# A change to a kernel

A Trainium2 kernel in raw Bass. Each change is traced through the code before it is run; then its result is given, and at the end why.

## The inputs

From the reference program:

~~~python
kernel_name = 'mk_sandwich_d1_jaxref_r2_2c6d74'
_drawn_inputs = setup_inputs
def setup_inputs(seed: int=0):
    np.random.seed(seed)
    _w = jnp.asarray
    def _L0_attn_setup():
        import jax, jax.numpy as jnp
        import numpy as np
        NUM_HEADS = 16
        key = jax.random.key(seed)
        ks = jax.random.split(key, 9)
        B, S, D = (2, 1024, 1024)
        scale = 1.0 / np.sqrt(D).astype(np.float32)
        x = jax.random.normal(ks[0], (B, S, D), jnp.float32)
        wq = jax.random.normal(ks[1], (D, D), jnp.float32) * scale
        wk = jax.random.normal(ks[2], (D, D), jnp.float32) * scale
        wv = jax.random.normal(ks[3], (D, D), jnp.float32) * scale
        wo = jax.random.normal(ks[4], (D, D), jnp.float32) * scale
        bq = jax.random.normal(ks[5], (D,), jnp.float32) * 0.02
        bk = jax.random.normal(ks[6], (D,), jnp.float32) * 0.02
        bv = jax.random.normal(ks[7], (D,), jnp.float32) * 0.02
        bo = jax.random.normal(ks[8], (D,), jnp.float32) * 0.02
        return {'x': x, 'wq': wq, 'bq': bq, 'wk': wk, 'bk': bk, 'wv': wv, 'bv': bv, 'wo': wo, 'bo': bo}
    _L0_attn_in = _L0_attn_setup()
    def _L0_ffn_setup():
        import jax, jax.numpy as jnp
        import numpy as np
        B, T, D = (4, 512, 1024)
        N, S, H = (8, 8, 8)
        ETA = 1.0
        key = jax.random.key(seed)
        ks = jax.random.split(key, 9)
        return {'x': jax.random.normal(ks[0], (B, T, D), jnp.float32), 'select_weight': jax.random.normal(ks[1], (N, D, S), jnp.float32) / D, 'select_mean_diff': jax.random.normal(ks[2], (N, D), jnp.float32) / D, 'imp_center': jax.random.normal(ks[3], (N,), jnp.float32), 'imp_slope': jax.random.normal(ks[4], (N,), jnp.float32) * 5.0, 'lora_update': jax.random.normal(ks[5], (N, D, H), jnp.float32) * 0.02, 'lora_degen': jax.random.normal(ks[6], (N, D, H), jnp.float32) * 0.02, 'bias_w': jax.random.normal(ks[7], (N, D), jnp.float32) * 0.02, 'debias_w': jax.random.normal(ks[8], (N, D), jnp.float32) * 0.02}
    _L0_ffn_in = _L0_ffn_setup()
    _d = {'L0_attn_x': _L0_attn_in['x'], 'L0_attn_wq': _L0_attn_in['wq'], 'L0_attn_bq': _L0_attn_in['bq'], 'L0_attn_wk': _L0_attn_in['wk'], 'L0_attn_bk': _L0_attn_in['bk'], 'L0_attn_wv': _L0_attn_in['wv'], 'L0_attn_bv': _L0_attn_in['bv'], 'L0_attn_wo': _L0_attn_in['wo'], 'L0_attn_bo': _L0_attn_in['bo'], 'L0_ffn_select_weight': _L0_ffn_in['select_weight'], 'L0_ffn_select_mean_diff': _L0_ffn_in['select_mean_diff'], 'L0_ffn_imp_center': _L0_ffn_in['imp_center'], 'L0_ffn_imp_slope': _L0_ffn_in['imp_slope'], 'L0_ffn_lora_update': _L0_ffn_in['lora_update'], 'L0_ffn_lora_degen': _L0_ffn_in['lora_degen'], 'L0_ffn_bias_w': _L0_ffn_in['bias_w'], 'L0_ffn_debias_w': _L0_ffn_in['debias_w']}
    _x0 = _d['L0_attn_x']
    _d['L0_attn_x'] = jax.random.normal(jax.random.fold_in(jax.random.key(seed), 1), (2, 2048, 1024), dtype=_x0.dtype)
    del _x0
    return _d
def setup_inputs(seed=0):
    import zlib
    import numpy as np
    out = dict(_drawn_inputs(seed))
    spreads = {}
    factors = {'L0_attn_bq': 4.513, 'L0_attn_bk': 8.0, 'L0_ffn_debias_w': 5.239}
    for name, (base, spread) in spreads.items():
        noise = np.random.default_rng([zlib.crc32(name.encode()), seed]).standard_normal(out[name].shape)
        drawn = base * np.exp(spread * noise) if base else spread * noise
        out[name] = jnp.asarray(drawn.astype(out[name].dtype))
    for name, factor in factors.items():
        out[name] = (out[name] * factor).astype(out[name].dtype)
    return out
~~~

## The kernel

This version passes the check below. Parts that the changes do not touch are left out, as marked.

~~~python
import math
from collections import namedtuple
from contextlib import ExitStack
import concourse.bass as bass
from concourse import mybir
ALU = mybir.AluOpType
ACT = mybir.ActivationFunctionType
F32 = mybir.dt.float32
F16 = mybir.dt.float16
AX_X = mybir.AxisListType.X
P = 128
B, S, D, H = 2, 2048, 1024, 16
HD = D // H
BH = B * H
KT = D // P
# ... lines 16 to 21 left out
X_SCALE, W_SCALE, QKV_SCALE, P_SCALE = 2.0 ** 4, 2.0 ** 8, 2.0 ** 3, 2.0 ** 8
LOG_P_SCALE = math.log(P_SCALE)
PROJ_UNSCALE = QKV_SCALE / (X_SCALE * W_SCALE)
SOFTMAX_SCALE = HD ** -0.5 / QKV_SCALE ** 2
OUT_UNSCALE = 1.0 / (QKV_SCALE * W_SCALE)
FFN_SCALE = 2.0 ** 12
# ... lines 28 to 31 left out
W_COLS = KT * P + P
# ... lines 33 to 59 left out
P_BLOCKS, HL_BLOCKS, PT_BLOCKS, T_RING = 24, 40, 40, 16
TASK_BLOCKS = [step.blocks for p in range(PAIRS) for step in steps_of(p) for h in range(2)]
def ring(capacity):
    at, before, live, pos = [], [], [], 0
    for n, nb in enumerate(TASK_BLOCKS):
        pos = 0 if pos + nb > capacity else pos
        before.append([m for m in live if at[m] < pos + nb and pos < at[m] + TASK_BLOCKS[m]])
# ... lines 67 to 73 left out
N_UNIT = 12
UNITS = {"start": [(m, c) for c in range(4) for m in "vkq"],
# ... lines 76 to 88 left out
order_of = lambda p: UNITS["start" if p == 0 else KIND.get(p - 1, "mid")]
WHICH = {"q": 0, "k": 1, "v": 2}
# ... lines 91 to 96 left out
units_of = lambda p: min(p + 1, PAIRS - 1)
SPLITS = {"mid": {2: "q", 5: "k", 14: "v"}, "pre": {2: "q", 13: "k", 16: "v"}, "turn": {2: "q", 13: "k", 16: "v"}}
SPLITS["first"] = {1: "v", 4: "q", 7: "k", 14: "v"}
SPLITS["prelast"], SPLITS["last"] = {2: "q"}, {}
last_step = lambda kind, m: max(i for i, (u, part, n) in enumerate(UNIT_AT[kind]) if UNITS[kind][u][0] == m)
assert all(last_step(kind, m) < i for kind in ("mid", "pre", "turn") for i, m in SPLITS[kind].items() if m != "q")
LN_TILES = S // P
NORM_STEPS = {tile: [divmod(7 * tile + i, NSTEP) for i in (2, 4, 6)] for tile in range(LN_TILES)}
def norm_tiles(p, i, part):
    return [tile for tile, at in NORM_STEPS.items() if at[part] == (p, i)]
TURN_CHUNKS = [0, 1, 3, 2]
# ... lines 108 to 114 stand in the diff
LAST_CHUNK = N_UNIT - 3
X_RING = 8
def units_ending(kind, i):
    return [u for u, part, n in UNIT_AT[kind][i:i + 1] if part == n - 1] if i >= 0 else []
def attend_phase(nc, x, w_pairs, mask_in, xn_scratch, o_scratch, arena, fin):
    with ExitStack() as ctx:
        sb = lambda name, shape, dt: ctx.enter_context(nc.sbuf_tensor(name, shape, dt))
        sem = lambda name: ctx.enter_context(nc.semaphore(name))
        xt = arena[:].rearrange("p (l k n) -> p l k n", l=2, k=KT)
        w_raw = sb("w_raw", [P, W_COLS], F32)
        w = fin["w_qkv"]
        bias_cols = sb("bias_cols", [P, 2], F32)
        bv_row = sb("bv_row", [P, P], F32)
        full = [sb(f"full{i}", [P, 512], F32) for i in range(2)]
        nat = [sb(f"nat{i}", [P, 4, S], F16) for i in range(2)]
        v = [sb(f"v{i}", [P, QT, 2, 2, HD + 2], F16) for i in range(2)]
        probs = sb("probs", [P, P_BLOCKS * P], F32)
        hl = sb("hl", [P, 2 * HL_BLOCKS * P], F16)
        pt = sb("pt", [P, 2 * PT_BLOCKS, P], F16)
# ... lines 134 to 142 left out
        o_hl = sb("o_hl", [P, 2, 4, 2, 2 * HD], F16)
# ... lines 144 to 151 left out
        odd_mean = sb("odd_mean", [P, 1], F32)
# ... lines 153 to 161 left out
        xn_stored = sem("xn_stored")
        x_loaded = [sem(f"x_loaded{i}") for i in range(X_RING + 1)]
        stats_done = sem("stats_done_a")
        moments_done = sem("moments_done_a")
        odd_mean_done = sem("odd_mean_done")
        odd_square_done = sem("odd_square_done")
        first_ps_done = sem("first_ps_done")
        var_done = sem("var_done_a")
        rstd_done = sem("rstd_done_a")
        x_norm_done = sem("x_norm_done")
        xn_hi_done = sem("xn_hi_done")
# ... lines 173 to 178 stand in the diff
        full_done = sem("full_done")
        unit_hi_done = sem("unit_hi_done")
        unit_lo_done = sem("unit_lo_done")
        s_done = sem("s_done")
        mask_done = sem("mask_done")
        max_done = sem("max_done")
        bias_done = sem("bias_done")
        exp_done = sem("exp_done")
        p_hi_done = sem("p_hi_done")
        p_lo_done = sem("p_lo_done")
        pt_done = [sem(f"pt_done{i}") for i in range(T_RING)]
# ... lines 190 to 207 left out
        ffn_hi_done = sem("ffn_hi_done")
        wo_sum_done = sem("wo_sum_done")
        wo_mean_done = sem("wo_mean_done")
        wo_centered = sem("wo_centered")
        wo_hi_done = sem("wo_hi_done")
        wo_lo_done = sem("wo_lo_done")
        wo_lo_late = sem("wo_lo_late")
        x_view = x.rearrange("(b t p) d -> b t p d", b=B, p=P)
        v_left = v[PAIRS % 2][:].rearrange("p t l h f -> p (t l h f)")
        wo_raw = ([nat[PAIRS % 2][:, k, :].bitcast(F32) for k in range(4)]
# ... lines 218 to 223 stand in the diff
            for p in range(PAIRS):
                body(p, KIND.get(p, "mid"))
        def step_of(p, i, kind):
            if i + LAG < NSTEP:
                return p, i + LAG
            return None if kind == "last" else (p + 1, i + LAG - NSTEP)
        def weight_at(p, m):
            return 3 * p + ({"k": 1, "v": 2, "q": 3} if p else {"v": 1, "k": 2, "q": 3})[m]
        def next_split(p, i):
            p, i = divmod(p * NSTEP + i, NSTEP)
            kind = KIND.get(p, "mid")
            m = SPLITS[kind].get(i) if p >= 0 else None
# ... lines 236 to 239 left out
        def bank_of(p, u):
            return s_ps[S_RING - 1][:, 0:512] if p == 0 and u % 2 and u < LAST_CHUNK else u_ps[:]
        def dst_of(p, m, c, part):
            if m == "v":
                return v[p % 2][:, 4 * c:4 * c + 4, part, :, 0:HD]
            return nat[p % 2][:, 2 * WHICH[m] + part, c * 512:(c + 1) * 512]
# ... lines 246 to 249 left out
        def probs_of(n):
            return probs[:, P_AT[n] * P:(P_AT[n] + TASK_BLOCKS[n]) * P]
# ... lines 252 to 263 left out
            return xt[:, part, :, i * P:(i + 1) * P]
        def first_ps(i):
            return s_ps[i % 2][:].rearrange("p (k n) -> p k n", k=KT)
        def shaped(m, tile):
            return tile[:].rearrange("p (t h f) -> p t h f", t=4, h=2) if m == "v" else tile[:]
        block = ctx.enter_context(nc.Block())
        @block.sync
        def _(sp):
            def load_x(tile, sem_, b, t):
                sp.dma_start(tile, x_view[b, t]).then_inc(sem_, 16)
            def transpose_x(n, i, source):
# ... lines 275 to 280 stand in the diff
                sp.dma_start(w_raw[:], w_pairs[p % HALF_PAIRS, WHICH[m]]).then_inc(w_loaded, 16)
            def transpose_probs(p, i):
                for h in range(2):
                    n = NTASK * p + 2 * i + h
                    read = max([n - T_RING] + PT_BEFORE[n]) + 1
                    if read >= 1:
                        sp.wait_ge(pv_done, read)
                    sp.wait_ge(p_lo_done, n + 1)
                    sp.dma_start_transpose(pt_of(n), hl_of(n, 2)).then_inc(pt_done[n % T_RING], 16)
            def store_rows(p, half):
                sp.wait_ge(o_lo_done, 2 * p + half + 1)
# ... lines 292 to 295 left out
            def body(p, kind):
                for i in range(NSTEP):
                    n = TURN_STEPS.get(kind, {}).get(i)
# ... lines 299 to 303 left out
                    for tile in norm_tiles(*((p, i - 1) if i else (p - 1, NSTEP - 1)), 2):
                        sp.wait_ge(xn_lo_done, LN_TILES + tile + 1)
                        sp.dma_start(xn_scratch[tile], xn[:]).then_inc(xn_stored, 16)
                        if tile + 1 < LN_TILES:
                            load_x(x_in[:], x_loaded[X_RING], 1, tile + 1)
                    if p == 0 and i == 0:
                        load_x(x_in[:], x_loaded[X_RING], 1, 0)
# ... lines 311 to 314 left out
                    if split:
                        target, m = split
                        after = {"q": (target + 1, "k"), "k": (target, "v"), "v": (target, "q")}[m]
                        if after[0] < PAIRS:
                            load_weight(*after)
# ... lines 320 to 326 left out
                    if kind == "last":
                        for k in ([0, 1] if i == 0 else [i + 1] if i < KT - 2 else []):
# ... lines 329 to 332 left out
                            if k == 6:
                                sp.wait_ge(w_lo_done, 3 * PAIRS)
# ... lines 335 to 338 left out
                        for tile, source in fin["row_loads"]:
                            sp.dma_start(tile, source).then_inc(rows_loaded, 16)
                    if kind == "last" and i == KT:
                        sp.wait_ge(wo_lo_done, 1)
                        sp.dma_start(wo_raw[KT - 1], fin["w_view"][KT - 1]).then_inc(wo_loaded[KT - 1], 16)
                    if kind == "last" and KT <= i < KT + 3:
                        for tile, source in fin["loads"][2 * (i - KT):2 * (i - KT + 1)]:
                            sp.dma_start(tile, source).then_inc(fin_loaded, 16)
                    if kind == "last" and i == NSTEP - LAG:
                        fin["load_o"](sp, 1)
                        fin["load_x"](sp, 1)
# ... lines 350 to 369 stand in the diff
                    load_weight(1, "v")
                transpose_probs(0, i)
            pairs(body)
        @block.tensor
        def _(pe):
            def scores(p, i):
                n = NTASK * p + 2 * i
                for t, k0, nb, acc in steps_of(p)[i].parts:
                    pe.wait_ge(unit_lo_done, units_before(p, [("q", t // 4)] + [("k", c) for c in range((k0 + nb + 3) // 4)]))
                if n >= S_RING - 1:
                    pe.wait_ge(exp_done, n + 2 - S_RING)
# ... lines 381 to 406 left out
                for at, (k, acc) in enumerate(blocks):
                    hi, lo = pt_of(n)[:, at, :], pt_of(n)[:, step.blocks + at, :]
                    v_hi, v_lo = (v[p % 2][:, k, part, h, 0:HD + 1] for part in range(2))
                    dst = o_acc[:, acc, h, :]
                    first = step.opens and h == 0 and at == 0
                    last = step.closes and h == 1 and at == step.blocks - 1
                    nc.tensor.matmul(dst, lo, v_hi, start=first, stop=False)
                    nc.tensor.matmul(dst, hi, v_lo, start=False, stop=False)
                    mm = nc.tensor.matmul(dst, hi, v_hi, start=False, stop=last)
                mm.then_inc(pv_done, 1)
            def first_tile(i):
# ... lines 418 to 424 stand in the diff
                    pe.wait_ge(xn_lo_done, i - 1)
                for k in range(KT):
                    last = nc.tensor.transpose(s_ps[i % 2][:, k * P:(k + 1) * P], x_first[i][:, k * P:(k + 1) * P],
                                               fin["ident"][:])
                last.then_inc(first_ps_done, 1)
            def project(p, u, a0, a1):
                m, c = order_of(p)[u]
                bank = bank_of(p, u)
                hi, lo = (w[:, WHICH[m], part, :].rearrange("p (k n) -> p k n", k=KT) for part in range(2))
                if a0 == 0:
                    pe.wait_ge(w_lo_done, weight_at(p, m))
                    if p == HALF_PAIRS:
                        tiles = LN_TILES - PE_TILES + 4 * (TURN_CHUNKS.index(c) + 1)
                        for i in range(4):
                            pe.wait_ge(xt_done[i], 4 * tiles)
                    if p == 0 and m != "v":
                        for i in range(4 * c, 4 * c + 4):
                            first_tile(i)
                    free = N_UNIT * p + u if p >= 1 or u >= LAST_CHUNK else u - 1
                    if free >= 1:
                        pe.wait_ge(full_done, free)
                for a in range(a0, a1):
                    k, toks = (a, slice(c * 512, (c + 1) * 512)) if m != "v" else (
                        a % KT, slice((4 * c + a // KT) * P, (4 * c + a // KT + 1) * P))
                    first, last = a == 0, a == ATOMS[m] - 1
                    if p == 0 and m == "v" and a % KT == 0:
                        first_tile(4 * c + a // KT)
                    if m == "v":
                        dst = bank[:, a // KT * P:(a // KT + 1) * P]
                        nc.tensor.matmul(dst, xt[:, 1, k, toks], hi[:, k, :], start=first, stop=False)
                        nc.tensor.matmul(dst, xt[:, 0, k, toks], lo[:, k, :], start=False, stop=False)
                        mm = nc.tensor.matmul(dst, xt[:, 0, k, toks], hi[:, k, :], start=False, stop=last)
                    else:
                        nc.tensor.matmul(bank, lo[:, k, :], xt[:, 0, k, toks], start=first, stop=False)
                        nc.tensor.matmul(bank, hi[:, k, :], xt[:, 1, k, toks], start=False, stop=False)
                        mm = nc.tensor.matmul(bank, hi[:, k, :], xt[:, 0, k, toks], start=False, stop=last)
                    if last:
                        mm.then_inc(unit_done, 1)
            def body(p, kind):
                for i in range(NSTEP):
                    step = step_of(p, i, kind)
                    if step:
                        scores(*step)
                    for u, part, count in UNIT_AT[kind][i:i + 1]:
                        atoms = ATOMS[order_of(units_of(p))[u][0]] // count
                        project(units_of(p), u, part * atoms, (part + 1) * atoms)
# ... lines 471 to 482 stand in the diff
            for i in range(LAG):
                scores(0, i)
                project(0, LAST_CHUNK + i, 0, ATOMS[order_of(0)[LAST_CHUNK + i][0]])
            pairs(body)
            pe.wait_ge(exp_done, NTASK * PAIRS)
            pe.wait_ge(wo_lo_done, WO_LOW_EARLY)
            pe.wait_ge(wo_lo_late, KT - WO_LOW_EARLY)
            pe.wait_ge(fin["ot_loaded"][0], 16)
            for h in range(2):
                project_half(nc, fin, 0, h)
        @block.vector
        def _(dve):
# ... lines 495 to 510 left out
            def norm_apply(i, tile):
                dve.wait_ge(rstd_done, i + 1)
                if by_scalar(i):
                    nc.vector.tensor_scalar(tile, tile, odd_mean[:], rstd[:, i % 2:i % 2 + 1], ALU.add,
                                            ALU.mult).then_inc(x_norm_done, 1)
                else:
                    nc.vector.tensor_scalar(tile, tile, moments[:, 0:1], rstd[:, i % 2:i % 2 + 1], ALU.subtract,
                                            ALU.mult).then_inc(x_norm_done, 1)
            def xn_low(i, tile, out):
                dve.wait_ge(xn_hi_done, i + 1)
                nc.vector.scalar_tensor_tensor(out[:, D:2 * D], tile, X_SCALE, out[:, 0:D], ALU.mult,
                                               ALU.subtract).then_inc(xn_lo_done, 1)
            def first_low(i):
                if i < PE_TILES:
                    dve.wait_ge(xn_hi_done, i + 1)
                    nc.vector.scalar_tensor_tensor(first_xt(i, 1), first_ps(i), X_SCALE, first_xt(i, 0), ALU.mult,
                                                   ALU.subtract).then_inc(xn_lo_done, 1)
# ... lines 528 to 540 stand in the diff
                bank = bank_of(p, u)
                dve.wait_ge(unit_done, N_UNIT * p + u + 1)
                dve.wait_ge(w_lo_done, weight_at(p, m))
                if N_UNIT * p + u >= 2:
                    dve.wait_ge(unit_lo_done, N_UNIT * p + u - 1)
                if m == "v":
                    nc.vector.scalar_tensor_tensor(full[u % 2][:].rearrange("p (t f) -> p t f", t=4),
                                                   bank.rearrange("p (t f) -> p t f", t=4), PROJ_UNSCALE,
                                                   bv_row[:].unsqueeze(1).broadcast_to([P, 4, P]), ALU.mult,
                                                   ALU.add).then_inc(full_done, 1)
                else:
                    nc.vector.tensor_scalar(full[u % 2][:], bank, PROJ_UNSCALE,
                                            bias_cols[:, WHICH[m]:WHICH[m] + 1], ALU.mult, ALU.add).then_inc(full_done, 1)
            def row_max(p, i):
# ... lines 555 to 567 left out
                for h in range(2):
# ... lines 569 to 574 left out
                    for (t, k0, nb, acc), first, end in places:
                        found += 1
                        dve.wait_ge(max_done, found)
                        nc.vector.tensor_scalar(exp_bias[:, step.round, acc, h:h + 1], neg_max[:, step.round, acc, h:h + 1],
                                                SOFTMAX_SCALE, LOG_P_SCALE, ALU.mult, ALU.add).then_inc(bias_done, 1)
# ... lines 580 to 586 left out
            def output_read(p, r):
# ... lines 588 to 592 left out
                nc.vector.tensor_tensor(o_part[:], o_acc[:, 0:2], factor[:].unsqueeze(3).broadcast_to([P, 2, 2, HD + 1]),
                                        ALU.mult).then_inc(part_done, 1)
# ... lines 595 to 598 left out
                nc.vector.tensor_tensor(o_rows[:, 1, slot_of(rounds_of(p)[r][1]) % 4], o_acc[:, 2, :, 0:HD],
                                        inv_short[:].unsqueeze(2).broadcast_to([P, 2, HD]), ALU.mult).then_inc(
# ... lines 601 to 610 left out
            def center_wo(k):
                raw, mean = wo_raw[k], wo_mean[:, k:k + 1]
                if k >= WO_BY_ACT:
                    dve.wait_ge(wo_loaded[k], 16)
                    nc.vector.tensor_reduce(mean, raw, AX_X, ALU.add).then_inc(wo_sum_done, 1)
                dve.wait_ge(wo_sum_done, k + 1)
                nc.vector.tensor_scalar(mean, mean, 1.0 / D, None, ALU.mult).then_inc(wo_mean_done, 1)
                dve.wait_ge(wo_mean_done, k + 1)
                nc.vector.tensor_scalar(raw, raw, mean, W_SCALE, ALU.subtract, ALU.mult).then_inc(wo_centered, 1)
# ... lines 620 to 626 left out
            def split_ffn_weights():
                low, bias_hi, bias_lo = slice(0, LOWS), slice(BIAS_HI, BIAS_HI + N_EXP), slice(BIAS_LO, BIAS_LO + N_EXP)
                dve.wait_ge(ffn_hi_done, 4)
                for to, raw, hi, rows, scale in (("ffn_lo", "ffn_w", "ffn_hi", slice(0, P), FFN_SCALE),
                                                 ("mix_w2", "degen", "mix_w1", low, W_SCALE),
                                                 ("mix_w2", "bias", "bias_hi", bias_lo, W_SCALE)):
                    nc.vector.scalar_tensor_tensor(fin[to][rows], fin[raw][rows], scale, fin[hi][rows], ALU.mult,
                                                   ALU.subtract)
            def body(p, kind):
                for i in range(NSTEP):
# ... lines 637 to 652 left out
                    for tile in norm_tiles(p, i, 0):
                        norm_stats(LN_TILES + tile, x_in[:], x_loaded[X_RING], tile)
# ... lines 655 to 658 left out
                    if kind == "last":
                        if i == 6:
                            dve.wait_ge(unit_done, N_UNIT * PAIRS)
                            nc.vector.memset(fin["mix_w2"][:], 0.0).then_inc(mix_set, 1)
                            nc.vector.memset(fin["bias"][:], 0.0).then_inc(mix_set, 1)
# ... lines 664 to 667 left out
                        for n, row in enumerate(("bo_row", "degen", "bias")):
# ... lines 669 to 677 left out
            norm_stats(0, x_first[0], x_loaded[0], 0)
            for j in range(LN_TILES // 2):
                even, odd = 2 * j, 2 * j + 1
                norm_apply(even, x_first[even % X_RING])
                if even + 2 < LN_TILES:
                    norm_stats(even + 2, x_first[(even + 2) % X_RING], x_loaded[(even + 2) % X_RING], (even + 2) // X_RING)
                norm_apply(odd, x_first[odd % X_RING])
# ... lines 685 to 688 left out
                for u in START_AT.get(j, []):
                    unit_full(0, u)
            for u in range(FIRST_LATE, LAST_CHUNK):
                unit_full(0, u)
            dve.wait_ge(consts_loaded, 32)
            for i in range(LAG):
                row_max(0, i)
                unit_full(0, LAST_CHUNK + i)
                if i == 1:
                    split_weight(1, "k")
            pairs(body)
        @block.scalar
        def _(act):
            def xn_high(i, tile, out):
# ... lines 703 to 712 stand in the diff
                act.wait_ge(full_done, N_UNIT * p + u + 1)
                if m == "v" and p >= 2:
                    act.wait_ge(pv_done, NTASK * (p - 1))
                if m != "v" and p >= 2:
                    act.wait_ge(s_done, NTASK * (p - 1))
                nc.scalar.activation(dst_of(p, m, c, 0), shaped(m, full[u % 2]), ACT.Copy).then_inc(unit_hi_done, 1)
            def exponentials(p, i, h):
                step, n = steps_of(p)[i], NTASK * p + 2 * i + h
                act.wait_ge(bias_done, 2 * parts_before(p, i) + (h + 1) * len(step.parts))
                if P_BEFORE[n]:
                    act.wait_ge(p_lo_done, max(P_BEFORE[n]) + 1)
                at = 0
                for t, k0, nb, acc in step.parts:
                    cols = slice(at, at + nb * P)
                    last = nc.scalar.activation(probs_of(n)[:, cols], s_ps[n % S_RING][:, cols], ACT.Exp,
                                                bias=exp_bias[:, step.round, acc, h:h + 1], scale=SOFTMAX_SCALE)
# ... lines 729 to 733 left out
                nc.scalar.activation(hl_of(n, 0), probs_of(n), ACT.Copy).then_inc(p_hi_done, 1)
            def chunk_factors(p, r):
# ... lines 736 to 739 left out
                for h in range(2):
                    last = nc.scalar.activation(factor[:, :, h], exp_bias[:, r, 0:2, h], ACT.Exp,
                                                bias=bias_min[:, h:h + 1], scale=-1.0)
                last.then_inc(factor_done, 1)
            def rows_high(n):
# ... lines 745 to 748 left out
                nc.scalar.activation(o_hl[:, :, :, 0].rearrange("p w t c -> p (w t) c"),
                                     o_rows[:].rearrange("p w t h f -> p (w t) (h f)"), ACT.Copy).then_inc(o_hi_done, 1)
            def wo_sum(k):
                act.wait_ge(wo_loaded[k], 16)
                nc.scalar.activation(xn[:, 0:D], wo_raw[k], ACT.Copy, accum_out=wo_mean[:, k:k + 1]).then_inc(wo_sum_done, 1)
            def wo_high(k):
                act.wait_ge(wo_centered, k + 1)
                act.wait_ge(unit_done, N_UNIT * PAIRS)
                nc.scalar.activation(fin["w_hi"][:, k, :], wo_raw[k], ACT.Copy).then_inc(wo_hi_done, 1)
            def row_sum(n, row):
                act.wait_ge(rows_loaded, 16 * len(fin["row_loads"]))
                nc.scalar.activation(fin["mix_w1"][:], row, ACT.Copy, scale=1.0 / D,
                                     accum_out=row_mean[:, n:n + 1]).then_inc(fin_mean_done, 1)
            def ffn_high(n):
                bias_hi, bias_lo = slice(BIAS_HI, BIAS_HI + N_EXP), slice(BIAS_LO, BIAS_LO + N_EXP)
                to, raw, rows, scale = (("ffn_hi", "ffn_w", slice(0, P), FFN_SCALE),
                                        ("mix_w1", "degen", slice(0, P), W_SCALE),
                                        ("mix_w2", "bias", bias_hi, W_SCALE), ("bias_hi", "bias", bias_lo, W_SCALE))[n]
                act.wait_ge(fin_centered, 3)
                act.wait_ge(fin_loaded, 16 * len(fin["loads"]))
                nc.scalar.activation(fin[to][rows], fin[raw][rows], ACT.Copy, scale=scale).then_inc(ffn_hi_done, 1)
            def body(p, kind):
                for i in range(NSTEP):
# ... lines 772 to 792 left out
                    for n, row in enumerate(("bo_row", "degen", "bias")):
                        if kind == "last" and i == 11 + n:
                            row_sum(n, fin[row][:])
                    if kind == "last" and i == 15:
                        for n in range(4):
                            ffn_high(n)
                    for tile in norm_tiles(p, i, 1):
                        if tile > 0:
                            act.wait_ge(xn_stored, 16 * tile)
                        xn_high(LN_TILES + tile, x_in[:], xn)
                if kind == "last":
                    rows_high(2 * p + 1)
            def odd_stats(i):
                act.wait_ge(x_loaded[i % X_RING], 16 * (i // X_RING + 1))
# ... lines 807 to 816 stand in the diff
                    act.wait_ge(first_ps_done, i + 1)
# ... lines 818 to 824 stand in the diff
                first_high(2 * j)
                if j in FIRST_SPLITS:
                    split_weight(0, FIRST_SPLITS[j])
                first_high(2 * j + 1)
                if 2 * j + 3 < LN_TILES:
                    odd_stats(2 * j + 3)
                for u in START_AT.get(j, []):
                    unit_high(0, u)
            for u in range(FIRST_LATE, LAST_CHUNK):
                unit_high(0, u)
# ... lines 835 to 840 stand in the diff
                unit_high(0, LAST_CHUNK + i)
                if i == 1:
                    split_weight(1, "k")
            pairs(body)
        @block.gpsimd
        def _(pool):
            nc.gpsimd.memset(eps[:], EPS).then_inc(pool_set, 1)
            nc.gpsimd.memset(minus_half[:], -0.5).then_inc(pool_set, 1)
            pool.wait_ge(pool_set, 2)
            def norm_scale(i):
                if i >= 1:
                    pool.wait_ge(rstd_done, i)
                if by_scalar(i):
                    pool.wait_ge(odd_square_done, i // 2 + 1)
                    nc.gpsimd.tensor_scalar(var_eps[:], odd_square[:], 1.0 / D, EPS, ALU.mult, ALU.add).then_inc(var_done, 1)
# ... lines 856 to 871 left out
            def long_rows(p, r):
# ... lines 873 to 876 left out
                nc.gpsimd.tensor_tensor(o_rows[:, 0, slot_of(rounds_of(p)[r][0]) % 4], o_long[:, :, 0:HD],
                                        inv_long[:].unsqueeze(2).broadcast_to([P, 2, HD]), ALU.mult).then_inc(
# ... lines 879 to 913 left out
            for j in range(LN_TILES // 2):
# ... lines 915 to 917 left out
                for u in START_AT.get(j - 1, []):
# ... lines 919 to 921 left out
            for u in range(FIRST_LATE, LAST_CHUNK):
                unit_low(0, u)
            for i in range(LAG):
                for h in range(2):
                    probs_low(0, i, h)
                unit_low(0, LAST_CHUNK + i)
            pairs(body)
def finish_inputs(nc, ctx, x, o_scratch, wo, b_o, ident_in, ffn_in, ffn_probe, ffn_mix, own_in, rank_in, center, slope):
    arena = ctx.enter_context(nc.sbuf_tensor("arena", [P, 2 * KT * S], F16))
# ... lines 931 to 940 left out
    sem = lambda name: ctx.enter_context(nc.semaphore(name))
# ... lines 942 to 944 left out
    w_qkv = outer("w", [P, 3, 2, KT * P], F16)
    x_raw = outer("x_in", [P, D], F32)
    x_pair = outer("xn", [P, 2 * D], F16)
    fin = dict(
# ... lines 949 to 951 left out
        x_first=[x_raw[:], x_pair[:].bitcast(F32)],
# ... lines 953 to 959 left out
        w_hi=by_block(place(KT * D, F16)),
        w_lo=by_block(place(KT * D, F16)),
        bo_row=place(D, F32),
        ffn_w=by_block(place(KT * FF, F32)),
        ffn_hi=by_block(place(KT * FF, F16)),
        ffn_lo=by_block(place(KT * FF, F16)),
        probe=by_block(place(KT * 2 * N_EXP, F32)),
        degen=place(D, F32),
        bias=place(D, F32),
        bias_hi=place(D, F16),
        mix_w1=place(D, F16),
        mix_w2=place(D, F16),
# ... lines 972 to 983 left out
    def load_x(sp, m):
        sp.dma_start(fin["x_first"][m % 3], fin["x_view"][m // QT, m % QT]).then_inc(fin["x_loaded"][m % 3], 16)
    fin["load_o"], fin["load_x"] = load_o, load_x
    fin["row_loads"] = [(fin["bo_row"][:], b_o.partition_broadcast(P)),
                        (fin["degen"][0:LOWS], ffn_mix[0:LOWS]), (fin["degen"][LOWS:P], ffn_mix[0:LOWS]),
                        (fin["bias"][BIAS_HI:BIAS_HI + N_EXP], ffn_mix[LOWS:]),
                        (fin["bias"][BIAS_LO:BIAS_LO + N_EXP], ffn_mix[LOWS:])]
# ... lines 991 to 1004 left out
def finish_phase(nc, fin, out):
    with ExitStack() as ctx:
        sb = lambda name, shape, dt: ctx.enter_context(nc.sbuf_tensor(name, shape, dt))
        sem = lambda name: ctx.enter_context(nc.semaphore(name))
# ... lines 1009 to 1023 left out
        fin["x_first"].append(sb("x_in_c", [P, D], F32)[:])
        x_in = fin["x_first"]
# ... lines 1026 to 1028 left out
        x2_hl = ring(2, "x2_hl", [P, 2 * D], F16)
        x2t = ring(2, "x2t", [P, 2 * KT, P], F16)
# ... lines 1031 to 1046 left out
        ident16 = sb("ident16_c", [P, P], F16)
        low_rank = sb("low_rank", [P, LOWS], F32)
        mix = sb("mix", [P, 2 * P], F16)
        mix_t = sb("mix_t", [P, 2 * P], F16)
# ... lines 1051 to 1139 left out
        def _(pe):
            def project(m, h):
                if h == 0:
                    pe.wait_ge(ot_loaded[m % OT], 16 * (m // OT + 1))
                if m >= 2:
                    pe.wait_ge(attn_done, 2 * (m - 2) + 1 + h)
                project_half(nc, fin, m, h)
# ... lines 1147 to 1185 left out
            def step(m, has):
                if has(0) and m >= 1:
                    project(m, 0)
# ... lines 1189 to 1202 left out
                if has(0) and m >= 1:
                    project(m, 1)
# ... lines 1205 to 1210 left out
        def _(dve):
# ... lines 1212 to 1215 left out
            def attention_out(m, h):
# ... lines 1217 to 1220 left out
                nc.vector.scalar_tensor_tensor(attn[m % 2][:, halves[h]], proj_ps[m % 2][h][:], OUT_UNSCALE,
                                               bo_row[:, halves[h]], ALU.mult, ALU.add).then_inc(attn_done, 1)
            def residual(m):
# ... lines 1224 to 1228 left out
                nc.vector.scalar_tensor_tensor(x1[m % X1][:], attn[m % 2][:], attn_rstd[m % SC][:], x_in[m % XIN],
                                               ALU.mult, ALU.add).then_inc(x1_done, 1)
# ... lines 1231 to 1249 left out
            def gate_logits(m):
                dve.wait_ge(dots_ps_done, m + 1)
                dve.wait_ge(norm2_done, m + 1)
                counted(nc.vector.scalar_tensor_tensor(dots[:], dots_ps[:, 0:128], DOTS_UNSCALE, offsets[:, 0:128],
                                                       ALU.mult, ALU.subtract))
                nc.vector.scalar_tensor_tensor(dist, dots_ps[:, DIF], -2.0 * DOTS_UNSCALE * DIST_SCALE, offsets[:, DIF],
                                               ALU.mult, ALU.add).then_inc(dots_read, 1)
                settled()
                dve.wait_ge(dots_read, m + 1)
                counted(nc.vector.scalar_tensor_tensor(dots2[:], dots[:, SEL], DIST_SCALE, dots[:, SEL], ALU.mult, ALU.mult))
# ... lines 1260 to 1264 left out
                counted(nc.vector.tensor_tensor(score, num, inv, ALU.mult))
# ... lines 1266 to 1268 left out
                nc.vector.tensor_tensor(logit, off, slope_row[:], ALU.mult).then_inc(logit_done, 1)
            def gates(m):
# ... lines 1271 to 1280 left out
                counted(nc.vector.tensor_scalar(sel_out[m % 2][:], sel_scale[m % 2][:], 1.0 / W_SCALE, None, ALU.mult))
                counted(nc.vector.tensor_scalar(sel_rest[m % 2][:], sel_scale[m % 2][:], -1.0 / X_SCALE, 1.0 / X_SCALE,
                                                ALU.mult, ALU.add))
                counted(nc.vector.scalar_tensor_tensor(first, gate, sel_scale[m % 2][:], rank[:], ALU.is_equal, ALU.mult))
# ... lines 1285 to 1294 left out
                counted(nc.vector.tensor_tensor(low_rank[:].rearrange("p (n h) -> p n h", n=N_EXP),
                                                dots[:, LOW].rearrange("p (n h) -> p n h", n=N_EXP),
                                                chosen.unsqueeze(2).broadcast_to([P, N_EXP, N_LOW]), ALU.mult))
# ... lines 1298 to 1303 left out
            def ffn_out(m):
# ... lines 1305 to 1308 left out
                nc.vector.scalar_tensor_tensor(y[m % 2][:], x2[m % X2][:], sel_rest[m % 2][:], mixed[m % 2][:], ALU.mult,
                                               ALU.add).then_inc(y_done, 1)
            def last_residual(m):
# ... lines 1312 to 1314 left out
                if m < LAST:
                    nc.vector.scalar_tensor_tensor(result[m % 2][:], y[m % 2][:], y_rstd[m % SC][:], x1[m % X1][:],
                                                   ALU.mult, ALU.add).then_inc(result_done, 1)
                else:
                    for h in range(2):
                        nc.vector.scalar_tensor_tensor(result[m % 2][:, halves[h]], y[m % 2][:, halves[h]],
                                                       y_rstd[m % SC][:], x1[m % X1][:, halves[h]], ALU.mult,
                                                       ALU.add).then_inc(result_done, 1)
            def step(m, has):
                if m == 0:
                    dve.wait_ge(own_ps_done, 1)
                    nc.vector.tensor_tensor(own_dots[:], dots_ps[0:2 * N_EXP, :], own[:], ALU.mult).then_inc(own_done, 1)
                if m == 1:
                    dve.wait_ge(offsets_ps_done, 1)
                    nc.vector.tensor_copy(offsets[:, 0:128], dots_ps[:, 0:128]).then_inc(offsets_done, 1)
                    nc.vector.tensor_scalar(offsets[:, DIF], dots_ps[:, DIF], DIST_SCALE, None, ALU.mult).then_inc(
# ... lines 1331 to 1357 left out
        def _(act):
            def sum_squares(n, tile, to, done):
                nc.scalar.activation(square[n][:], tile, ACT.Square, accum_out=to).then_inc(done, 1)
# ... lines 1361 to 1365 left out
            def x1_moments(m):
# ... lines 1367 to 1370 left out
                nc.scalar.activation(square[0][:], x1[m % X1][:], ACT.Copy, scale=-1.0 / D,
                                     accum_out=neg_mean[m % SC][:]).then_inc(x1_mean_done, 1)
                act.wait_ge(x1_mean_done, m + 1)
                nc.scalar.activation(square[0][:], x1[m % X1][:], ACT.Square, bias=neg_mean[m % SC][:],
                                     accum_out=x1_sum[m % SC][:]).then_inc(x1_sum_done, 1)
            def x2_norm(m):
# ... lines 1377 to 1380 left out
                nc.scalar.activation(x2[m % X2][:], x1[m % X1][:], ACT.Identity, bias=shift[m % SC][:],
                                     scale=x1_rstd[m % SC][:]).then_inc(x2_done, 1)
            def x2_high(m):
# ... lines 1384 to 1386 left out
                nc.scalar.activation(x2_hl[m % 2][:, 0:D], x2[m % X2][:], ACT.Copy).then_inc(x2_hi_done, 1)
            def last_high():
                act.wait_ge(dots_ps_done, LAST - 1)
                for h in range(2):
                    act.wait_ge(last_ps_done, h + 1)
                    nc.scalar.activation(last_half(h, 0), proj_ps[(LAST - 1) % 2][h][:], ACT.Copy).then_inc(x2_hi_done, 1)
            def gate_exp(m):
                act.wait_ge(logit_done, m + 1)
                nc.scalar.activation(select[:, 6, :], select[:, 5, :], ACT.Exp, scale=-1.0).then_inc(gate_exp_done, 1)
            def mix_transposed(m):
# ... lines 1397 to 1399 left out
                nc.scalar.activation(mix_t[:], mix_ps[:], ACT.Copy).then_inc(mix_t_done, 1)
            def ffn_gated(m):
                for h in range(2):
# ... lines 1403 to 1405 left out
                    nc.scalar.activation(mixed[m % 2][:, halves[h]], ffn_ps[h][:], ACT.Copy,
                                         scale=sel_out[m % 2][:]).then_inc(mixed_done, 1)
# ... lines 1408 to 1433 left out
        def _(pool):
            nc.gpsimd.memset(minus_half[:], -0.5).then_inc(set_done, 1)
            pool.wait_ge(set_done, 1)
            def zero_mean_rstd(m, total, var, rstd, total_done, var_done, rstd_done, read):
# ... lines 1438 to 1440 left out
                nc.gpsimd.tensor_scalar(var[m % SC][:], total[m % SC][:], 1.0 / D, EPS, ALU.mult, ALU.add).then_inc(
# ... lines 1442 to 1444 left out
            def x2_scale(m):
# ... lines 1446 to 1450 left out
                nc.gpsimd.tensor_scalar(x1_mean_sq[at][:], x1_sum[at][:], 1.0 / D, None, ALU.mult).then_inc(part2_done, 1)
                nc.gpsimd.tensor_scalar(x1_var[at][:], x1_sum[at][:], X_SCALE ** -2 / D, X_SCALE ** -2 * EPS, ALU.mult,
# ... lines 1453 to 1456 left out
                nc.gpsimd.tensor_tensor(shift[at][:], neg_mean[at][:], x1_rstd[at][:], ALU.mult).then_inc(shift_done, 1)
                pool.wait_ge(part2_done, 2 * m + 1)
                nc.gpsimd.tensor_tensor(part2[at][:], x1_mean_sq[at][:], x1_rstd[at][:], ALU.mult).then_inc(part2_done, 1)
                pool.wait_ge(part2_done, 2 * m + 2)
                nc.gpsimd.tensor_tensor(norm2[at][:], part2[at][:], x1_rstd[at][:], ALU.mult).then_inc(norm2_done, 1)
# ... lines 1462 to 1469 left out
def attention_ffn(nc, x, w_pairs, w_o, b_o, ffn_in, ffn_probe, ffn_mix, center, slope, ident, mask, own,
                  rank, out):
    xn_scratch = nc.dram_tensor("xn_scratch", (S // P, P, 2 * D), F16, kind="Internal").ap()
    o_scratch = nc.dram_tensor("o_scratch", (B, QT, P, KT, 2 * P), F16, kind="Internal").ap()
    with ExitStack() as ctx:
        fin = finish_inputs(nc, ctx, x, o_scratch, w_o, b_o, ident, ffn_in, ffn_probe, ffn_mix, own, rank, center, slope)
        attend_phase(nc, x, w_pairs, mask, xn_scratch, o_scratch, fin["arena"], fin)
        finish_phase(nc, fin, out)
def kernel(L0_attn_x, L0_attn_wq, L0_attn_bq, L0_attn_wk, L0_attn_bk, L0_attn_wv, L0_attn_bv, L0_attn_wo, L0_attn_bo,
# ... lines 1479 to 1489 left out
    bias = np.zeros((hp, 3, P, P), np.float32)
    bias[:, 0, :, 0], bias[:, 1, :, 0] = a(L0_attn_bq).reshape(hp, P), a(L0_attn_bk).reshape(hp, P)
    bias[:, 2] = np.broadcast_to(a(L0_attn_bv).reshape(hp, 1, P), (hp, P, P))
    w_pairs = np.concatenate([w_in, bias], axis=3)
    expert = np.concatenate([np.repeat(np.arange(N_EXP), N_SEL), N_EXP + np.repeat(np.arange(N_EXP), N_LOW),
                             np.arange(N_EXP)])
    arrays = {
        "x": a(L0_attn_x).reshape(B * S, D),
        "w_pairs": w_pairs,
# ... lines 1499 to 1521 left out
~~~

## The check

Each version is built for the chip and then run in the instruction-level simulator with its race detector on. The run must end, and the outputs must be finite and agree with the reference within bounds. A version can fail by a data race, a semaphore race, a deadlock, NaN or inf, wrong values, a read of memory that it has not written, or a refusal by the build. The simulator fills memory that was never written with NaN and refuses most reads of bytes that still belong to an earlier tile.

## Change 1, to the kernel above

~~~diff
--- before.py
+++ after.py
@@ -108,7 +108,7 @@
 TURN_TILES = [4 * c + i for c in TURN_CHUNKS for i in range(4)]
 TURN_STEPS = {"pre": {i: n for n, i in enumerate((6, 7, 9, 10, 11, 13, 14, 16))},
               "turn": {i: 8 + n for n, i in enumerate((0, 1, 3, 4, 5, 7, 8, 9))}}
-PE_TILES = 4
+PE_TILES = 8
 START_AT = {2: [0], 3: [1], 4: [2], 5: [3], 6: [4, 5], 7: [6]}
 FIRST_LATE = 7
 FIRST_SPLITS = {0: "v", 1: "k", 2: "q"}
@@ -173,6 +173,7 @@
         xn_lo_done = sem("xn_lo_done")
         xt_done = [sem(f"xt_done{i}") for i in range(4)]
         w_loaded = sem("w_loaded")
+        first_loaded = {m: sem(f"first_loaded_{m}") for m in "vkq"}
         w_hi_done = sem("w_hi_done")
         w_lo_done = sem("w_lo_done")
         unit_done = sem("unit_done")
@@ -218,6 +219,8 @@
                   + [v_left[:, k * 2 * D:(k + 1) * 2 * D].bitcast(F32) for k in range(2)] + [w_raw[:, 0:D]])
         wo_raw.append(wo_raw[0])
         pt_left = pt[:].rearrange("p b n -> p (b n)")
+        first_raw = {"v": w_raw[:], "k": probs[:, 512:512 + W_COLS], "q": probs[:, 512 + W_COLS:512 + 2 * W_COLS]}
+        first_square = probs[:, 0:512].bitcast(F16)
         x_first = ([nat[1][:, k, :].bitcast(F32) for k in range(4)]
                    + [pt_left[:, k * 2 * D:(k + 1) * 2 * D].bitcast(F32) for k in range(X_RING - 4)])
         def pairs(body):
@@ -275,6 +278,8 @@
                 tok = i * P
                 sp.dma_start_transpose(xt.rearrange("p l k n -> p (l k) n")[:, :, tok:tok + P], source).then_inc(
                     xt_done[n % 4], 16)
+            def load_first_weight(m):
+                sp.dma_start(first_raw[m], w_pairs[0, WHICH[m]]).then_inc(first_loaded[m], 16)
             def load_weight(p, m):
                 if weight_at(p, m) > 1:
                     sp.wait_ge(w_lo_done, weight_at(p, m) - 1)
@@ -350,20 +355,19 @@
                 if kind == "last":
                     store_rows(p, 1)
             load_x(x_first[0], x_loaded[0], 0, 0)
-            load_weight(0, "v")
+            load_first_weight("v")
             sp.dma_start(fin["ident"][:], fin["ident_in"]).then_inc(consts_loaded, 16)
             sp.dma_start(mask[:], mask_in).then_inc(consts_loaded, 16)
             for i in range(1, X_RING):
                 load_x(x_first[i], x_loaded[i], 0, i)
+                if i in (3, 5):
+                    load_first_weight({3: "k", 5: "q"}[i])
             for i in range(LN_TILES):
                 sp.wait_ge(xn_lo_done, i + 1)
                 if i + X_RING < LN_TILES:
                     load_x(x_first[i % X_RING], x_loaded[i % X_RING], 0, i + X_RING)
                 if i >= PE_TILES:
                     transpose_x(i, i, first_hl(i))
-                after = {1: "k", 3: "q"}.get(i)
-                if after:
-                    load_weight(0, after)
             load_weight(1, "k")
             for i in range(LAG):
                 if i == 2:
@@ -418,7 +422,7 @@
                 if i < PE_TILES:
                     pe.wait_ge(xn_lo_done, i + 1)
                 else:
-                    pe.wait_ge(xt_done[i % 4], 16 * (i // 4))
+                    pe.wait_ge(xt_done[i % 4], 16 * ((i - PE_TILES) // 4 + 1))
             def transpose_first(i):
                 pe.wait_ge(x_norm_done, i + 1)
                 if i >= 2:
@@ -471,12 +475,20 @@
                     for h in range(2):
                         times_v(p, i, h)
             pe.wait_ge(consts_loaded, 32)
-            for i in range(PE_TILES):
+            for i in range(4):
                 transpose_first(i)
                 if i >= 1:
                     project(0, 0, (i - 1) * KT, i * KT)
             project(0, 0, 3 * KT, 4 * KT)
-            for u in range(1, LAST_CHUNK):
+            transpose_first(4)
+            project(0, 1, 0, KT)
+            transpose_first(5)
+            project(0, 2, 0, KT)
+            for i in (6, 7):
+                transpose_first(i)
+                project(0, 3, (i - 6) * KT, (i - 5) * KT)
+            project(0, 3, 2 * KT, 4 * KT)
+            for u in range(4, LAST_CHUNK):
                 project(0, u, 0, ATOMS[order_of(0)[u][0]])
             pe.wait_ge(set_done, 2)
             pe.wait_ge(full_done, LAST_CHUNK)
@@ -528,13 +540,14 @@
                 else:
                     xn_low(i, x_first[i % X_RING], first_hl(i))
             def split_weight(p, m):
+                raw = w_raw[:] if p else first_raw[m]
                 dve.wait_ge(w_hi_done, weight_at(p, m))
                 if m == "v":
-                    nc.vector.tensor_scalar(bv_row[:], w_raw[:, KT * P:W_COLS], QKV_SCALE, None, ALU.mult)
+                    nc.vector.tensor_scalar(bv_row[:], raw[:, KT * P:W_COLS], QKV_SCALE, None, ALU.mult)
                 else:
-                    nc.vector.tensor_scalar(bias_cols[:, WHICH[m]:WHICH[m] + 1], w_raw[:, KT * P:KT * P + 1], QKV_SCALE,
+                    nc.vector.tensor_scalar(bias_cols[:, WHICH[m]:WHICH[m] + 1], raw[:, KT * P:KT * P + 1], QKV_SCALE,
                                             None, ALU.mult)
-                nc.vector.scalar_tensor_tensor(w[:, WHICH[m], 1, :], w_raw[:, 0:KT * P], W_SCALE, w[:, WHICH[m], 0, :],
+                nc.vector.scalar_tensor_tensor(w[:, WHICH[m], 1, :], raw[:, 0:KT * P], W_SCALE, w[:, WHICH[m], 0, :],
                                                ALU.mult, ALU.subtract).then_inc(w_lo_done, 1)
             def unit_full(p, u):
                 m, c = order_of(p)[u]
@@ -703,10 +716,13 @@
                 act.wait_ge(x_norm_done, i + 1)
                 nc.scalar.activation(out[:, 0:D], tile, ACT.Copy, scale=X_SCALE).then_inc(xn_hi_done, 1)
             def split_weight(p, m):
-                act.wait_ge(w_loaded, 16 * weight_at(p, m))
-                if p >= 1:
+                if p == 0:
+                    act.wait_ge(first_loaded[m], 16)
+                else:
+                    act.wait_ge(w_loaded, 16 * (weight_at(p, m) - 3))
                     act.wait_ge(unit_done, units_before(p - 1, [(m, c) for c in range(4)]))
-                nc.scalar.activation(w[:, WHICH[m], 0, :], w_raw[:, 0:KT * P], ACT.Copy, scale=W_SCALE).then_inc(
+                raw = w_raw[:] if p else first_raw[m]
+                nc.scalar.activation(w[:, WHICH[m], 0, :], raw[:, 0:KT * P], ACT.Copy, scale=W_SCALE).then_inc(
                     w_hi_done, 1)
             def unit_high(p, u):
                 m, c = order_of(p)[u]
@@ -807,10 +823,10 @@
                 if i >= 2:
                     act.wait_ge(x_norm_done, i - 1)
                     act.wait_ge(var_done, i - 1)
-                nc.scalar.activation(probs[:, 0:D], x_first[i % X_RING], ACT.Copy, scale=-1.0 / D,
+                nc.scalar.activation(first_square, x_first[i % X_RING], ACT.Copy, scale=-1.0 / D,
                                      accum_out=odd_mean[:]).then_inc(odd_mean_done, 1)
                 act.wait_ge(odd_mean_done, i // 2 + 1)
-                nc.scalar.activation(probs[:, D:2 * D], x_first[i % X_RING], ACT.Square, bias=odd_mean[:],
+                nc.scalar.activation(first_square, x_first[i % X_RING], ACT.Square, bias=odd_mean[:],
                                      accum_out=odd_square[:]).then_inc(odd_square_done, 1)
             def first_high(i):
                 if i < PE_TILES:
@@ -818,7 +834,7 @@
                     nc.scalar.activation(first_xt(i, 0), first_ps(i), ACT.Copy, scale=X_SCALE).then_inc(xn_hi_done, 1)
                 else:
                     if i >= PE_TILES + 4:
-                        act.wait_ge(xt_done[i % 4], 16 * (i // 4 - 1))
+                        act.wait_ge(xt_done[i % 4], 16 * ((i - PE_TILES) // 4))
                     xn_high(i, x_first[i % X_RING], first_hl(i))
             odd_stats(1)
             for j in range(LN_TILES // 2):
@@ -835,6 +851,7 @@
             for i in range(4):
                 act.wait_ge(xt_done[i], 16 * (LN_TILES - PE_TILES) // 4)
             act.wait_ge(xn_lo_done, LN_TILES)
+            act.wait_ge(w_lo_done, 3)
             for i in range(LAG):
                 for h in range(2):
                     exponentials(0, i, h)
~~~

### Trace

1. The hunks in order.
- `PE_TILES` 4→8: tiles 0..7 now go through PE transposes in `s_ps[i % 2]`, and tiles 8..15 through DMA transposes.
- Three semaphores `first_loaded[m]` are added.
- `first_raw` puts v in `w_raw`, k in `probs[:, 512:1664]` and q in `probs[:, 1664:2816]`. `first_square` is `probs[:, 0:512]` seen as F16.
- SP: `load_first_weight` is added. The v load stays early, k follows x tile 3, q follows x tile 5, and the old k/q loads are removed.
- PE `first_tile`: the `xt_done` count becomes `(i - PE_TILES) // 4 + 1`.
- PE startup: transposes 4..7 are interleaved with units 1, 2 and 3, and the loop then starts at u=4.
- DVE and ACT `split_weight`: `raw` is chosen by p, the p=0 wait is on `first_loaded`, and p≥1 waits on `w_loaded` with 3 fewer loads.
- ACT `odd_stats` writes `first_square` twice. `first_high` gets a new reuse count. `act.wait_ge(w_lo_done, 3)` is added before the exponentials.

2. Extents. `W_COLS` = 8·128+128 = 1152, so q ends at 512+2304 = 2816 of the 24·128 = 3072 F32 columns in `probs`. `first_square` is 512 F32 = 1024 F16 = D. The three regions are disjoint.

3. Could `odd_stats` race with itself in `first_square`? The Copy and the Square are separated by `act.wait_ge(odd_mean_done, i // 2 + 1)`. The next Copy, at i=3, follows `var_done` ≥ 2. Pool issues tile 1's var only after `odd_square_done` ≥ 1, so the Square has finished. The F16 output does not narrow the sum: the Trainium skill's ScalarE activation table page says the accumulator adds the fp32 results. Squares of normal draws also stay far below F16's limit.

4. Are raw weights overwritten while still in use? Exponentials write `probs`. ACT first waits for `w_lo_done` ≥ 3. Each increment comes from the low-part DVE instruction, issued after the bias read on a strict FIFO engine, and that instruction itself follows `w_hi_done`. All readers are covered. For `w_raw`, `load_weight(1, "k")` waits for `w_lo_done` ≥ `weight_at(1,"k")` − 1 = 3.

5. Counts on `w_loaded`. The first load through it is (1,"k"), with `weight_at` = 4, and ACT waits for 16·(4−3) = 16. Next comes (1,"v"), at 5, waiting for 32. Each target equals the total of all loads issued so far. The p=0 loads have one semaphore each, with target 16.

6. Counts on `xt_done`. DMA tiles are 8..15, two per semaphore. Tile 8 waits for 16·(0//4+1) = 16, and tile 12 for 32. ACT reuse at i=12 waits for 16·(4//4) = 16, tile 8's transpose. The final wait is 16·8//4 = 32. At `HALF_PAIRS`, the first turn chunk waits for 4·(8+4) = 48, two plus one transposes. The bodies of `first_hl` and the turn steps are left out, so their slots are not judged.

7. The PE startup run by hand. `UNITS["start"]` orders u=0 as v0, u=1 as k0, u=2 as q0 and u=3 as v1.
- Transposes 0..3 interleave with unit 0 as before. Its first trip waits for `w_lo_done` ≥ 1 and has free = −1.
- `transpose_first(4)` needs `x_norm_done` 5 and `xn_lo_done` 3. `project(0, 1, ...)` needs `w_lo_done` 2, tiles 0..3 (`xn_lo_done` 4), and free = 0.
- `transpose_first(5)` needs `xn_lo_done` 4. `project(0, 2, ...)` needs `w_lo_done` 3 and free = 1, so `full_done` ≥ 1.
- `transpose_first(6)` needs `x_norm_done` 7 and `xn_lo_done` 5. Then `project(0, 3, 0, KT)` has a0 == 0 and free = u − 1 = 2, so it executes `pe.wait_ge(full_done, 2)`.
- Only after that does `transpose_first(7)` issue.

8. Who raises `full_done` to 2? Only `unit_full` does. DVE calls `unit_full(0, 0)` in trip j=2 and `unit_full(0, 1)` in trip j=3, from the unchanged `START_AT = {2: [0], 3: [1], ...}`. The call stands after `norm_apply(odd, ...)` and the left-out lines 685 to 688.

9. Where does `first_low(7)` stand relative to that call? Lines 685 to 688 hide its exact text. Yet DVE's printed startup shows no `first_low` before the j loop, after `START_AT` within a trip, or after the loop. The sixteen calls must therefore lie in those four lines. Eight trips give two per trip, and four lines fit `first_low(even)`, the conditional split in two lines, and `first_low(odd)`, matching ACT's printed order. Trip j=3 thus runs the lows of tiles 6 and 7 before `unit_full(0, 1)`.

10. Do earlier trips proceed? At j=2, low 4 needs `first_ps_done` 5, which PE reaches after unit 0. Low 5 needs transpose 5, after unit 1, whose k split was done at j=1. `unit_full(0, 0)` then raises `full_done` to 1, and the q split raises `w_lo_done` to 3. At j=3, transpose 6 follows unit 2, which now has both. Low 6 completes and `xn_lo_done` reaches 7.

11. Low 7 waits for `xn_hi_done` ≥ 8, and 7 < `PE_TILES` sends it down the PSUM branch. ACT's `first_high(7)` waits for `first_ps_done` ≥ 8, which only `transpose_first(7)` provides. PE is held before it at `full_done` ≥ 2. That needs DVE's `unit_full(0, 1)`, which sits behind low 7 in the DVE stream. The cycle is PE → DVE → ACT → PE. Could another increment break it? `full_done` has reached only 1 and no other engine raises it; `first_ps_done` is raised only by PE. In the old code all transposes preceded unit 1, so no transpose stood behind this wait.

12. Remaining places. Unit 3's odd bank is `s_ps[S_RING - 1]`, and `first_ps` uses entries 0 and 1. The value of `S_RING` is left out, so separation is not established from the printed lines. It does not affect the wait cycle.

13. Weighing: the space, weight-load and DMA-count changes hold up. The cycle at tile 7 holds on every schedule, since each queue issues its waits in program order, and it comes early in startup, before any output. The one inference is the order inside lines 685 to 688, strongly fixed by the printed remainder. The forecast is a deadlock, with PE stopped at `full_done` ≥ 2 in unit 3.

Verdict before the run: it deadlocks (chance of passing: 5 in 100).

### Result

The version deadlocked.

~~~text
DeadlockException: Deadlock detected!
simulate(): machine quiescent with 8 timeline(s) still parked — deadlock:
  Core 0: ACT waits for PE, PE waits for DVE, DVE waits for ACT.
  Core 0: ACT is stuck at I-37559 (Activation, kernel.py:834): first_ps_done (Sem126) is 7 and must be >= 8. PE I-2303 (Matmult, kernel.py:431) would add 1, but comes 33 instructions after I-2269, where PE is stuck.
  Core 0: PE is stuck at I-2269 (EventSemaphore, just before kernel.py:458): full_done (Sem143) is 1 and must be >= 2. DVE I-30684 (TensorScalarPtr, kernel.py:565) would add 1, but comes 2 instructions after I-30681, where DVE is stuck; 190 more instructions would add to it.
  Core 0: DVE is stuck at I-30681 (TensorScalarPtr, kernel.py:538): xn_hi_done (Sem130) is 7 and must be >= 8. ACT I-37559 (Activation, kernel.py:834) would add 1, but ACT is stuck at it; 24 more instructions would add to it.
  Core 0: PL is stuck at I-42568 (TensorScalarPtr, kernel.py:872): odd_square_done (Sem125) is 4 and must be >= 5. ACT I-37565 (Activation, kernel.py:829) would add 1, but comes 3 instructions after I-37559, where ACT is stuck; 3 more instructions would add to it.
  Core 0: SP is stuck at I-80 (DMACopy, kernel.py:276): xn_lo_done (Sem131) is 7 and must be >= 8. DVE I-30681 (TensorScalarPtr, kernel.py:538) would add 1, but DVE is stuck at it; 24 more instructions would add to it.
~~~

## Trying a fix

Steps 7 to 11 found this fault: PE stands at `full_done` 1 of 2, DVE at `xn_hi_done` 7 of 8, ACT at `first_ps_done` 7 of 8. A repair must issue `transpose_first(7)` before unit 3's wait; unit 2's wait for 1 is harmless.

~~~diff
--- before.py
+++ after.py
@@ -487,6 +487,5 @@
             for i in (6, 7):
                 transpose_first(i)
-                project(0, 3, (i - 6) * KT, (i - 5) * KT)
-            project(0, 3, 2 * KT, 4 * KT)
+            project(0, 3, 0, 4 * KT)
             for u in range(4, LAST_CHUNK):
                 project(0, u, 0, ATOMS[order_of(0)[u][0]])
~~~

Transpose 7 needs `x_norm_done` 8 and `xn_lo_done` 6, both reached without `unit_full(0, 1)`. Low 7 then completes, `full_done` reaches 2 and unit 3 runs; no count or space changes. The remaining risk is what the stop hid: the left-out `first_hl` and turn steps with eight PE tiles, and the left-out `S_RING`, likely 3, which keeps unit 3's bank off the transposes. These probably hold. Chance of passing: 86 in 100.

The patched version passed the check.

The run confirms that `transpose_first(7)` ahead of unit 3 removes the cycle; the patched version was not run on a chip. The patch cures the fault and keeps transposes 4 to 6 interleaved with units 1 and 2. It no longer places unit 3's first quarter ahead of transpose 7. `START_AT`, which sets the trip of `unit_full(0, 1)`, is another place to mend, not tested. The try's sentence that a repair must issue `transpose_first(7)` before unit 3's wait is therefore too strict: an increment of `full_done` to 2 that DVE makes before low 7 would release that wait as well. The pass does not print `S_RING`; 3 stays a guess.

## Why change 1 failed

The rule that decides comes from the code: each queue meets its waits in program order, so an increment that stands behind a blocked wait is not made until that wait is released. If the release itself needs that increment, directly or through waits on other queues, none of the queues involved can go on. Before the change every startup transpose preceded unit 1, so none stood behind a wait on `full_done`. A chip would hang too (not run); the Trainium skill's page on debugging hangs lists unsatisfiable semaphore waits as a cause.

The trace in hindsight. Step 11 decided it, built on steps 7 and 8.

The extents (2816 of 3072), the `w_loaded` targets 16 and 32, and the `xt_done` targets 16, 32 and 48 recount correctly.

Step 9 inferred the contents of left-out lines; the message settles that tile 7's low part comes before the needed `full_done` increment. Step 6 left `first_hl` and the turn steps unjudged, and step 12 left `S_RING`. The deadlock does not settle these. The patched version keeps that code and passes, which shows no fault there but does not print the values.

To carry over. When a change puts work behind other work on one queue, as transposes behind projection units here, list every wait that now precedes the work. Check, trip by trip, that the increment which releases each wait does not itself need that work's result, directly or through other engines.
